# A change to a kernel

A Trainium2 kernel in raw Bass. Each change is traced through the code before it is run; then its result is given, and at the end why.

## The inputs

From the reference program:

~~~python
kernel_name = 'mk_adaln_ffn_d1_seqx_r8_fa4d2c'
_drawn_inputs = setup_inputs
def setup_inputs(seed: int=0):
    np.random.seed(seed)
    _w = jnp.asarray
    def _rec_inputs():
        import jax
        import jax.numpy as jnp
        _rk = jax.random.key(seed)
        x = -0.000125 + 0.9999 * jax.random.normal(jax.random.fold_in(_rk, 1), (128, 32, 512), jnp.float32)
        _lenS = 32 - jax.random.randint(jax.random.fold_in(_rk, 7), (128,), 0, max(1, 32 // 4) + 1, jnp.int32)
        _lenS2 = 32 - jax.random.randint(jax.random.fold_in(_rk, 8), (128,), 0, max(1, 32 // 4) + 1, jnp.int32)
        cond_128 = 0.0061147 + 1.02565 * jax.random.normal(jax.random.fold_in(_rk, 11), (128, 128), jnp.float32)
        fside_S_0 = -0.022604 + 0.987366 * jax.random.normal(jax.random.fold_in(_rk, 12), (32,), jnp.float32)
        return (x, cond_128, fside_S_0)
    x, cond_128, fside_S_0 = _rec_inputs()
    def _L0_cond_setup():
        import jax, jax.numpy as jnp
        import numpy as np
        from jax import lax
        N, C_IN, L = (32, 32, 512)
        C_OUT, K, GROUPS = (32, 9, 4)
        C_DIM, PAD, STRIDE = (128, 4, 1)
        key = jax.random.key(seed)
        k1, k2, k3, k4, k5 = jax.random.split(key, 5)
        x = jax.random.normal(k1, (N, C_IN, L), dtype=jnp.float32)
        c = jax.random.normal(k2, (N, C_DIM), dtype=jnp.float32)
        weight = jax.random.normal(k3, (C_OUT, C_IN // GROUPS, K), dtype=jnp.float32)
        c_weight = jax.random.normal(k4, (C_OUT, C_DIM), dtype=jnp.float32)
        bias = jax.random.normal(k5, (C_OUT,), dtype=jnp.float32)
        return {'x': x, 'c': c, 'weight': weight, 'c_weight': c_weight, 'bias': bias}
    _L0_cond_all = _L0_cond_setup()
    _L0_cond_in = {k: v for k, v in _L0_cond_all.items() if k in ('weight', 'c_weight')}
    del _L0_cond_all
    def _L0_ffn_setup():
        import jax, jax.numpy as jnp
        import numpy as np
        D = 512
        F = 1376
        B, S = (4, 256)
        key = jax.random.key(seed)
        k_x, k_g, k_u, k_d = jax.random.split(key, 4)
        scale = 0.02
        return {'x': jax.random.normal(k_x, (B, S, D), dtype=jnp.float32), 'W_gate': jax.random.normal(k_g, (F, D), dtype=jnp.float32) * scale, 'W_up': jax.random.normal(k_u, (F, D), dtype=jnp.float32) * scale, 'W_down': jax.random.normal(k_d, (D, F), dtype=jnp.float32) * scale}
    _L0_ffn_all = _L0_ffn_setup()
    _L0_ffn_in = {k: v for k, v in _L0_ffn_all.items() if k in ('W_gate', 'W_up', 'W_down')}
    del _L0_ffn_all
    return {'x': x, 'cond_128': cond_128, 'fside_S_0': fside_S_0, 'L0_cond_weight': _L0_cond_in['weight'], 'L0_cond_c_weight': _L0_cond_in['c_weight'], 'L0_ffn_W_gate': _L0_ffn_in['W_gate'], 'L0_ffn_W_up': _L0_ffn_in['W_up'], 'L0_ffn_W_down': _L0_ffn_in['W_down']}
def setup_inputs(seed=0):
    import zlib
    import numpy as np
    out = dict(_drawn_inputs(seed))
    spreads = {}
    factors = {}
    for name, (base, spread) in spreads.items():
        noise = np.random.default_rng([zlib.crc32(name.encode()), seed]).standard_normal(out[name].shape)
        drawn = base * np.exp(spread * noise) if base else spread * noise
        out[name] = jnp.asarray(drawn.astype(out[name].dtype))
    for name, factor in factors.items():
        out[name] = (out[name] * factor).astype(out[name].dtype)
    return out
~~~

## The kernel

This version passes the check below. Parts that the changes do not touch are left out, as marked.

~~~python
from contextlib import ExitStack
import concourse.bass as bass
from concourse import mybir
F32 = mybir.dt.float32
F32R = mybir.dt.float32r
BF16 = mybir.dt.bfloat16
ALU = mybir.AluOpType
ACT = mybir.ActivationFunctionType
P = 128
def adaln_ffn(nc, x, cond, bias, conv_w, ctx_w, w_gate, w_up, w_down, out):
    N, CH, L = x.shape
    _, CG, TAPS = conv_w.shape
    F = w_gate.shape[0]
    G = CH // CG
    PAD = TAPS // 2
    R = P // CG
    KC = L // P
    JJ = P // R
    WB = 4
    STEPS = L // R // WB
    TOK = WB * P
    OB = TOK // N
    FC = -(-F // P)
    HEAD_P = R - PAD
    HEAD0 = HEAD_P * CG
    HALO = TAPS - 1
    QN = HALO + R
    TB0 = (R - HALO) * CG
    ROW = L + PAD
    assert N == P and CG == 8 and R == 16 and KC == 4 and QN % 2 == 0 and CH * CG * TAPS == conv_w.shape[0] * conv_w.shape[1] * conv_w.shape[2]
    def width(fc):
        return min(P, F - fc * P)
    GATE, UP, DOWN = range(3)
    EC = 6
    E = 2 * EC
    PER_STEP = (1, 1, 1, 1, 1, 1, 1, 1)
    NPERM = 3
    PERM_AHEAD = 2
    NLATE = 4
    NDOWN = 2
    assert EC >= 3
    def late_before_up(f):
        return ([(DOWN, 0)] if f == 0 else []) + ([(GATE, f + 2)] if EC <= f + 2 < FC else [])
    def late_after_up(f):
        return ([(UP, f + 2)] if EC <= f + 2 < FC else []) + ([(DOWN, f + 1)] if f + 1 < FC else [])
# ... lines 46 to 48 left out
    UNITS = len(units)
    number = {unit: n for n, unit in enumerate(units)}
    def gu(v):
        return (v % 2, v // 2)
    def permuter(v):
        return "POOL" if v >= E and v % 2 == 1 else "ACT"
    def permuted(v):
        return sum(permuter(w) == permuter(v) for w in range(v + 1))
    def early_at(k):
        first = sum(PER_STEP[:k])
        return range(min(first, E), min(first + PER_STEP[k], E) if k < STEPS else E)
    with ExitStack() as ctx:
        def sb(name, shape, dt=F32, stack=ctx):
            return stack.enter_context(nc.sbuf_tensor(name, shape, dt))
        def ps(name, shape):
            return ctx.enter_context(nc.psum_tensor(name, shape, F32))
        def sem(name):
            return ctx.enter_context(nc.semaphore(name))
# ... lines 67 to 74 left out
        h_hi = sb("h_hi", [P, KC, TOK], F32R)
        h_lo = sb("h_lo", [P, KC, TOK], F32R)
        g_hi = sb("g_hi", [P, 2, TOK], F32R)
        g_lo = sb("g_lo", [P, 2, TOK], F32R)
        stage = sb("stage", [P, 2, KC, TOK])
        with ExitStack() as late:
            w_late = sb("w_late", [P, NLATE, ROW], F32, late)
            perm_late = sb("perm_late", [P, NPERM, L], F32, late)
            down_nat = sb("down_nat", [P, NDOWN, KC, P], F32, late)
        xt_hi = sb("xt_hi", [P, (2 * WB + 1) * P], F32R)
        xt_lo = sb("xt_lo", [P, (2 * WB + 1) * P], F32R)
        x_in = sb("x_in", [P, CG, P])
        x_blk = sb("x_blk", [P, WB, R, CG])
        win = sb("win", [P, JJ, P])
        head = sb("head", [P, P])
        act_f = sb("act_f", [P, TOK])
        res = sb("res", [P, OB, L])
        ctxb = sb("ctxb", [P, G, P])
        toep = sb("toep", [P, G, QN, CG])
        ta_hi = sb("ta_hi", [P, P], F32R)
        ta_lo = sb("ta_lo", [P, P], F32R)
        tb_hi = sb("tb_hi", [P, P], F32R)
        tb_lo = sb("tb_lo", [P, P], F32R)
        ident = sb("ident", [P, P])
        ctx_w_rep = res[:, 0, :].rearrange("d (g p o) -> d g p o", g=G, p=R)
        cond_nat = res[:, 1, 0:P]
        cond_t = res[:, 1, P:2 * P]
        ctx_w_nat = res[0:CH, 1, 256:384]
        conv_w_t = res[0:CG * TAPS, 1, 384:384 + 3 * CH // 2].bitcast(BF16).rearrange("k (a o) -> k a o", a=3)
        conv_w_nat = res[0:CH, 1, 432:432 + CG * TAPS]
        conv_w_rest = res[0:CG * TAPS, 2, 160:160 + 2 * CH].rearrange("k (a o) -> k a o", a=2)
        SEL_W = QN + R - 1
        select = res[0:CG * TAPS, 2, 0:CG * SEL_W // 2].bitcast(BF16).rearrange("k (s c) -> k s c", c=CG)
        bias_nat = res[0:1, 2, 320:320 + CH]
        ones = res[0:1, 2, 352:352 + P]
        bias_rep = res[0:1, 3, :].rearrange("d (g p o) -> d g p o", g=G, p=R)
        acc = ps("acc", [P, OB, L])
        gate_ps = ps("gate_ps", [P, TOK])
        up_ps = ps("up_ps", [P, TOK])
        xt_ps = ps("xt_ps", [P, WB * P])
        conv_ps = ps("conv_ps", [P, WB * P])
        small_in = sem("small_in")
        consts = sem("consts")
        setup_t = sem("setup_t")
        parts = sem("parts")
        setup_c = sem("setup_c")
        setup_mm = sem("setup_mm")
        setup_done = sem("setup_done")
        w_loaded = [sem(f"w_loaded{i}") for i in range(E)]
        late_loaded = [sem(f"late_loaded{i}") for i in range(NLATE)]
        down_loaded = [sem(f"down_loaded{i}") for i in range(NDOWN)]
        w_wrapped = sem("w_wrapped")
        w_permuted = {e: sem(f"w_permuted_{e}") for e in ("ACT", "POOL")}
        w_turned = sem("w_turned")
# ... lines 129 to 134 left out
        x_blocked = sem("x_blocked")
# ... lines 136 to 140 left out
        conv_done = sem("conv_done")
        conv_out = sem("conv_out")
        staged = [[sem(f"staged{half}_{i}") for i in range(KC)] for half in range(2)]
# ... lines 144 to 157 left out
        def weight_views(u, wgu, wd):
            kind, fc = units[u]
            w = width(fc)
            if u < E:
                bank = acc[:, u % OB, :]
            else:
                bank = (xt_ps, conv_ps)[(u - E) % 2][:]
            if kind == DOWN:
                return wd[0:w, fc, :], bank[0:w, :]
            return wgu[:, :, kind, fc * P:fc * P + w], bank.rearrange("p (i f) -> p i f", f=P)[:, :, 0:w]
        CPG = STEPS + 1
        LD = 16
        def split3(hi_w, lo_w, hi_x, lo_x):
            return ((hi_w, hi_x), (lo_w, hi_x), (hi_w, lo_x))
        def x_place(grp, i):
            return x_first[:, i - 1] if isinstance(grp, int) and i > 0 else x_in[:]
        def load_x(eng, grp, i):
            eng.dma_start(x_place(grp, i), x[:, bass.ds(grp * CG, CG), i * P:(i + 1) * P]
                          ).then_inc(x_first_loaded[i] if isinstance(grp, int) else x_loaded, LD)
        def blocks(grp, k):
            if isinstance(grp, int) and k % 2 == 1:
                return act_f[:].rearrange("n (b r c) -> n b r c", b=WB, r=R)
            return x_blk
        def copy_block(copy, grp, k):
            r0 = (k % 2) * WB * R
            copy(blocks(grp, k)[:, :, :, :], x_place(grp, k // 2)[:, :, r0:r0 + WB * R]
                 .rearrange("n c (b r) -> n b r c", r=R)).then_inc(x_blocked, 1)
        def w_nat(v):
            return w_early[:, v, :] if v < E else w_late[:, (v - E) % NLATE, :]
        def w_perm(v):
            return perm_early[:, v % NPERM, :] if v < E else perm_late[:, (v - E) % NPERM, :]
        def permute_w(eng, copy, v):
            w = width(v // 2)
            eng.wait_ge(w_wrapped, v + 1)
            if v >= E + NPERM or NPERM <= v < E:
                eng.wait_ge(w_turned, number[gu(v - NPERM)] + 1)
            elif v >= E:
                eng.wait_ge(conv_done, CPG)
            copy(w_perm(v)[0:w].rearrange("f (i p j) -> f i p j", i=KC, p=R),
                 w_nat(v)[0:w, PAD:ROW].rearrange("f (i j p) -> f i p j", i=KC, p=R)
                 ).then_inc(w_permuted[permuter(v)], 1)
        def load_w(eng, v):
            kind, fc = gu(v)
            w = width(fc)
            if v >= E + NLATE:
                eng.wait_ge(w_turned, number[gu(v - NLATE)] + 1)
            elif v == E:
                eng.wait_ge(conv_done, CPG)
            done = w_loaded[v] if v < E else late_loaded[(v - E) % NLATE]
            eng.dma_start(w_nat(v)[0:w, 0:L], (w_gate, w_up)[kind][fc * P:fc * P + w, :]).then_inc(done, LD)
        def windows(grp, i):
            if isinstance(grp, int) and i in (1, 2):
                return res[:, 2 * i - 2:2 * i, :].rearrange("p a (w n) -> p (a w) n", n=P)
            return win
        block = ctx.enter_context(nc.Block())
        @block.sync
        def _(sp):
            def stage_chunk(grp, i):
                sp.wait_ge(conv_out, CPG * grp + 2 * i + 3)
                for o in range(CG):
                    sp.dma_start(stage[:, o // OB, i, (o % OB) * P:(o % OB + 1) * P],
                                 windows(grp, i)[o:P:CG, :, :]).then_inc(staged[o // OB][i], LD)
            def load_res(blk):
                for tt in range(OB):
                    sp.dma_start(res[:, tt, :], x[:, bass.ds(blk * OB + tt, 1), :]).then_inc(res_loaded[tt], LD)
            def store_y(blk, last=False):
                for tt in range(OB):
                    sp.wait_ge(acc_free, OB * blk + tt + 1)
                    sp.dma_start(out[:, bass.ds(blk * OB + tt, 1), :], res[:, tt, :]).then_inc(y_stored[tt], LD)
                for tt in range(OB):
                    sp.wait_ge(y_stored[tt], LD * (blk + 1))
                if not last:
                    load_res(blk + 1)
            def load_down(fc):
                w = width(fc)
                if fc >= NDOWN:
                    sp.wait_ge(w_turned, number[DOWN, fc - NDOWN] + 1)
                sp.dma_start(down_nat[:, fc % NDOWN, :, 0:w], w_down[:, fc * P:fc * P + w].rearrange("(q d) f -> d q f", d=P)
                             ).then_inc(down_loaded[fc % NDOWN], LD)
            sp.dma_start(conv_w_nat, conv_w.rearrange("o c k -> o (c k)")).then_inc(small_in, LD)
            sp.dma_start(ctx_w_nat, ctx_w).then_inc(small_in, LD)
            sp.dma_start(cond_nat, cond).then_inc(small_in, LD)
            sp.dma_start(bias_nat, bias.rearrange("(a o) -> a o", a=1)).then_inc(small_in, LD)
            load_x(sp, 0, 0)
            for i in range(1, KC):
                load_w(sp, 2 * i - 2)
                load_w(sp, 2 * i - 1)
                load_x(sp, 0, i)
            for v in range(2 * KC - 2, E):
                load_w(sp, v)
            for i in range(KC):
                stage_chunk(0, i)
            for v in range(E, E + NLATE):
                load_w(sp, v)
            for half in range(2):
                sp.wait_ge(staged[half][KC - 1], LD * OB)
            for fc in range(NDOWN):
                load_down(fc)
            for i in (1, 2):
                for half in range(2):
                    sp.wait_ge(staged[half][i], LD * OB)
            load_res(0)
            for kind, fc in units[E:]:
                if kind == DOWN and fc >= NDOWN:
                    load_down(fc)
                elif kind != DOWN and 2 * fc + kind >= E + NLATE:
                    load_w(sp, 2 * fc + kind)
            sp.wait_ge(w_turned, UNITS)
            def iteration(g, conv):
                if conv:
                    sp.wait_ge(x_blocked, STEPS * (g + 1))
                    load_x(sp, g + 1, 0)
                store_y(2 * g)
                if conv:
                    for i in range(KC):
                        if i < KC - 1:
                            sp.wait_ge(x_blocked, STEPS * (g + 1) + 2 * i + 2)
                            load_x(sp, g + 1, i + 1)
                        if i == 0:
                            sp.wait_ge(h_lo_done, 2 * KC * (g + 1))
                        stage_chunk(g + 1, i)
                store_y(2 * g + 1, last=not conv)
# ... lines 280 to 283 left out
        def _(pool):
            pool.memset(ident[:], 0.0).then_inc(consts, 1)
            pool.memset(res[0:CG * TAPS, 2, 0:CG * SEL_W // 2], 0.0).then_inc(consts, 1)
            pool.memset(ones, 1.0).then_inc(consts, 1)
            pool.memset(tb_hi[:, 0:TB0].bitcast(F32), 0.0).then_inc(consts, 1)
            pool.memset(tb_lo[:, 0:TB0].bitcast(F32), 0.0).then_inc(consts, 1)
            pool.wait_ge(consts, 5)
            pool.affine_select(out=ident[:], in_=ident[:], compare_op=ALU.not_equal, fill=1.0, base=0,
                               pattern=[[-1, P]], channel_multiplier=1).then_inc(consts, 1)
            sel = select[:, R - 1:R - 1 + TAPS, :]
            pool.affine_select(out=sel, in_=sel, compare_op=ALU.not_equal, fill=1.0, base=0,
                               pattern=[[-1, TAPS], [-TAPS, CG]], channel_multiplier=1).then_inc(consts, 1)
            def block_x(grp, k):
                if isinstance(grp, int):
                    pool.wait_ge(x_first_loaded[k // 2], LD)
                elif k % 2 == 0:
                    pool.wait_ge(x_loaded, LD * (KC * (grp - 1) + k // 2 + 1))
                if not isinstance(grp, int):
                    pool.wait_ge(x_turned, STEPS * grp + k)
                elif k == 1:
                    pool.wait_ge(x_blocked, 1)
                else:
                    pool.wait_ge(x_turned, k - 1)
                pool.sem_inc(blocking, 1)
                copy_block(pool.tensor_copy, grp, k)
            def wrap_w(v):
                if v < E:
                    pool.wait_ge(w_loaded[v], LD)
                else:
                    pool.wait_ge(late_loaded[(v - E) % NLATE], LD * ((v - E) // NLATE + 1))
                w = width(v // 2)
                pool.tensor_copy(w_nat(v)[0:w, L:ROW], w_nat(v)[0:w, 0:PAD]).then_inc(w_wrapped, 1)
            for v in range(PERM_AHEAD):
                wrap_w(v)
            for k in range(STEPS + 1):
                if k < STEPS - 1:
                    block_x(0, k + 1)
                for u in early_at(k):
                    if u + PERM_AHEAD < E:
                        wrap_w(u + PERM_AHEAD)
            for v in range(E, 2 * FC):
                wrap_w(v)
                if permuter(v) == "POOL":
                    permute_w(pool, pool.tensor_copy, v)
            with pool.Fori(0, G - 1) as g:
                for k in range(STEPS):
                    block_x(g + 1, k)
        @block.tensor
        def _(pe):
            def setup_transposes():
                pe.wait_ge(consts, 7)
                pe.wait_ge(small_in, 4 * LD)
                pe.transpose(xt_ps[0:CG * TAPS, 0:CH], conv_w_nat, ident[0:CH, 0:CH])
                pe.transpose(xt_ps[:, P:P + CH], ctx_w_nat, ident[0:CH, 0:CH])
                pe.transpose(xt_ps[:, 2 * P:3 * P], cond_nat, ident[:]).then_inc(setup_t, 1)
            def setup_products():
                pe.wait_ge(setup_c, 1)
                for q in range(QN):
                    bank, at = (gate_ps, up_ps)[q // (QN // 2)], (q % (QN // 2)) * CH
                    first = QN - 1 - q
                    for n in range(3):
                        mm = pe.matmul(bank[:, at:at + CH], select[:, first:first + R, :], conv_w_t[:, n, :],
                                       start=n == 0, stop=n == 2)
                mm.then_inc(setup_mm, 1)
                for g in range(G):
                    pe.matmul(conv_ps[:, g * P:(g + 1) * P], ctx_w_rep[:, g, :, :], cond_t, start=True, stop=False)
                    mm = pe.matmul(conv_ps[:, g * P:(g + 1) * P], bias_rep[:, g, :, :], ones, start=False, stop=True)
                mm.then_inc(setup_mm, 1)
            def turn_x(grp, k):
                pe.wait_ge(x_blocked, STEPS * grp + k + 1)
                if isinstance(grp, int) and k == 0:
                    pe.wait_ge(setup_c, 1)
                else:
                    pe.wait_ge(xt_lo_done, STEPS * grp + k)
                for b in range(WB):
                    mm = pe.transpose(xt_ps[:, b * P:(b + 1) * P], blocks(grp, k)[:, b, :, :], ident[:])
                mm.then_inc(x_turned, 1)
            def conv_head(grp):
                pe.wait_ge(t_lo_done, grp + 1)
                pe.wait_ge(xt_lo_done, STEPS * grp + 1)
                if isinstance(grp, int):
                    pe.wait_ge(setup_done, 2)
                else:
                    pe.wait_ge(conv_out, CPG * grp)
                passes = split3(tb_hi, tb_lo, xt_hi, xt_lo)
                for n, (t, v) in enumerate(passes):
                    mm = pe.matmul(conv_ps[:, 0:P], t[:], v[:, 0:P], start=n == 0, stop=n == 2)
                mm.then_inc(conv_done, 1)
            def conv_step(grp, k):
                pe.wait_ge(conv_out, CPG * grp + k + 1)
                at = (k % 2) * WB * P
                for n, (t, v) in enumerate(split3(ta_hi, ta_lo, xt_hi, xt_lo)):
                    pe.matmul(conv_ps[:], t[:], v[:, at:at + WB * P], start=n == 0, stop=False)
                cols = (WB if k < STEPS - 1 else WB - 1) * P
                for n, (t, v) in enumerate(split3(tb_hi, tb_lo, xt_hi, xt_lo)):
# ... lines 379 to 382 left out
                    mm = pe.matmul(conv_ps[:, 0:cols], t[:], v[:, at + P:at + P + cols], start=False, stop=n == 2)
                mm.then_inc(conv_done, 1)
            def turn_w(u):
                kind, fc = units[u]
# ... lines 387 to 392 left out
                elif u == E + 1:
                    pe.wait_ge(conv_out, CPG)
                elif u >= OB:
                    pe.wait_ge(w_lo_done, u - OB + 1)
                if kind == DOWN:
                    pe.wait_ge(down_loaded[fc % NDOWN], LD * (fc // NDOWN + 1))
                    for dq in range(KC):
                        mm = pe.transpose(bank[:, dq * P:(dq + 1) * P], down_nat[:, fc % NDOWN, dq, 0:w], ident[:])
                else:
                    v = 2 * fc + kind
                    pe.wait_ge(w_permuted[permuter(v)], permuted(v))
                    for i in range(KC):
                        mm = pe.transpose(bank[:, i, :], w_perm(v)[0:w, i * P:(i + 1) * P], ident[0:w, 0:w])
                mm.then_inc(w_turned, 1)
            def product(bank, which, f, chunks=range(KC), fresh_at=None, last_read=False, new_w=False):
                w = width(f)
                if new_w:
                    pe.wait_ge(w_lo_done, number[which, f] + 1)
                for i in chunks:
# ... lines 412 to 416 left out
                    if last_read and i < KC - 1:
                        mm.then_inc(h_read, 1)
                return mm
            def down(t, blk, half, f, new_w=False):
                pe.wait_ge(g_lo_done, t + 1)
                if new_w:
                    pe.wait_ge(w_lo_done, number[DOWN, f] + 1)
                w = width(f)
                for tt in range(OB):
                    if f == 0 and not new_w:
                        pe.wait_ge(acc_free, OB * blk - OB + tt + 1)
                    at = slice(tt * P, (tt + 1) * P)
                    for n, (gs, wt) in enumerate(((g_hi, wd_hi), (g_hi, wd_lo), (g_lo, wd_hi))):
                        mm = pe.matmul(acc[:, tt, :], gs[0:w, (half * FC + f) % 2, at], wt[0:w, f, :], start=f == 0 and n == 0, stop=f == FC - 1 and n == 2)
                    if f == FC - 1 and tt < OB - 1:
                        mm.then_inc(y_done, 1)
                mm.then_inc(g_read, 1)
            setup_transposes()
            turn_x(0, 0)
            setup_products()
            for k in range(STEPS):
                if k < STEPS - 1:
                    turn_x(0, k + 1)
                for u in early_at(k):
                    turn_w(u)
                if k == 0:
# ... lines 443 to 447 left out
            product(up_ps, UP, 0, range(KC - 1), new_w=True)
            product(gate_ps, GATE, 0, [KC - 1], fresh_at=0).then_inc(gate_done, 1)
            product(up_ps, UP, 0, [KC - 1]).then_inc(up_done, 1)
            def ffn_block(g, half, conv, new_w=False):
                blk = 2 * g + half
                for f in range(FC):
# ... lines 454 to 467 left out
                    if more:
                        pe.wait_ge(g_done, t + 1)
                        product(up_ps, UP, nf, last_read=nf == FC - 1, new_w=new_w and nf > 0).then_inc(up_done, 1)
                    if new_w:
                        for unit in late_after_up(f):
# ... lines 473 to 483 left out
        @block.scalar
        def _(act):
            def hi(dst, src):
                return act.activation(dst, src, ACT.Copy)
            def split_toep(grp):
                if isinstance(grp, int):
                    act.wait_ge(setup_done, 1)
                else:
                    act.wait_ge(conv_done, CPG * grp)
                hi(ta_hi[:], toep[:, bass.ds(grp, 1), HALO:QN, :])
                hi(tb_hi[:, TB0:P], toep[:, bass.ds(grp, 1), 0:HALO, :]).then_inc(t_hi_done, 1)
            def split_x(grp, k):
                if k >= 2:
                    act.wait_ge(conv_done, CPG * grp + k)
                elif not isinstance(grp, int):
                    act.wait_ge(conv_done, CPG * grp)
                act.wait_ge(x_turned, STEPS * grp + k + 1)
                at = (k % 2) * WB * P
                last = hi(xt_hi[:, at:at + WB * P], xt_ps[:])
                if k % 2 == 0 and k > 0:
                    last = hi(xt_hi[:, 2 * WB * P:], xt_ps[:, 0:P])
                last.then_inc(xt_hi_done, 1)
            def split_w(u):
                act.wait_ge(w_turned, u + 1)
                dst, src = weight_views(u, wgu_hi, wd_hi)
                hi(dst, src).then_inc(w_hi_done, 1)
            def split_h(grp, half, first=False):
                blk = 2 * grp + half
                for i in range(KC):
                    act.wait_ge(staged[half][i], LD * OB * (grp + 1))
                    if first:
                        pass
                    elif i < KC - 1:
                        act.wait_ge(h_read, (KC - 1) * (blk - 1) + i + 1)
                    else:
                        act.wait_ge(up_done, FC * blk)
                    hi(h_hi[:, i, :], stage[:, half, i, :]).then_inc(h_hi_done, 1)
            def sigmoid(s, f, first=False):
                act.wait_ge(gate_done, s + 1)
                if not first:
                    act.wait_ge(g_lo_done, s)
                w = width(f)
                act.activation(act_f[0:w, :], gate_ps[0:w, :], ACT.Sigmoid).then_inc(sig_done, 1)
            def split_g(s, f, slot, unused=False):
                act.wait_ge(g_done, s + 1)
                if not unused:
                    act.wait_ge(g_read, s - 1)
                w = width(f)
                hi(g_hi[0:w, slot, :], act_f[0:w, :]).then_inc(g_hi_done, 1)
            def weights(u):
                if u + PERM_AHEAD < E:
                    permute_w(act, hi, u + PERM_AHEAD)
                split_w(u)
            act.wait_ge(consts, 7)
            act.activation(head[0:1, 0:1], ones[0:1, 0:1], ACT.Sigmoid)
            act.wait_ge(x_first_loaded[0], LD)
            copy_block(hi, 0, 0)
            split_x(0, 0)
            for v in range(PERM_AHEAD):
                permute_w(act, hi, v)
            split_toep(0)
            for k in range(STEPS):
# ... lines 546 to 553 left out
            split_g(0, 0, 0, unused=True)
            def ffn_block(g, half, conv, new_w=False):
                for f in range(FC):
                    s, nf = (2 * g + half) * FC + f + 1, (f + 1) % FC
# ... lines 558 to 577 left out
            with act.Fori(0, G - 1) as g:
                ffn_block(g, 1, True)
                ffn_block(g + 1, 0, True)
            ffn_block(G - 1, 1, False)
        @block.vector
        def _(dve):
            def lo(dst, src, hi_part):
                return dve.tensor_tensor(dst, src, hi_part.bitcast(F32), ALU.subtract)
            def turn_small():
                dve.wait_ge(setup_t, 1)
                for n in range(3):
                    rest = xt_ps[0:CG * TAPS, 0:CH] if n == 0 else conv_w_rest[:, n - 1, :]
                    dve.tensor_copy(conv_w_t[:, n, :], rest).then_inc(parts, 1)
                    if n < 2:
                        dve.wait_ge(parts, 2 * n + 1)
                        dve.tensor_tensor(conv_w_rest[:, n, :], rest, conv_w_t[:, n, :], ALU.subtract).then_inc(parts, 1)
                        dve.wait_ge(parts, 2 * n + 2)
                dve.tensor_copy(cond_t, xt_ps[:, 2 * P:3 * P])
                dve.tensor_copy(ctx_w_rep, xt_ps[:, P:P + CH].rearrange("d (g a o) -> d g a o", g=G, a=1)
                                .broadcast_to([P, G, R, CG]))
                dve.wait_ge(small_in, 4 * LD)
                dve.tensor_copy(bias_rep, bias_nat.rearrange("d (g a o) -> d g a o", g=G, a=1)
                                .broadcast_to([1, G, R, CG])).then_inc(setup_c, 1)
            def read_toep():
                dve.wait_ge(setup_mm, 1)
                for n, bank in enumerate((gate_ps, up_ps)):
                    q0 = n * (QN // 2)
                    last = dve.tensor_copy(toep[:, :, q0:q0 + QN // 2, :],
                                           bank[:, 0:QN // 2 * CH].rearrange("p (q g o) -> p g q o", g=G, o=CG))
                last.then_inc(setup_done, 1)
            def read_ctx():
                dve.wait_ge(setup_mm, 2)
                dve.tensor_copy(ctxb[:].rearrange("p g n -> p (g n)"), conv_ps[:]).then_inc(setup_done, 1)
            def split_toep(grp):
                if isinstance(grp, int):
                    dve.wait_ge(setup_done, 1)
                dve.wait_ge(t_hi_done, grp + 1)
                lo(ta_lo[:].rearrange("p (q o) -> p q o", o=CG), toep[:, bass.ds(grp, 1), HALO:QN, :],
                   ta_hi[:].rearrange("p (q o) -> p q o", o=CG))
                lo(tb_lo[:, TB0:P], toep[:, bass.ds(grp, 1), 0:HALO, :], tb_hi[:, TB0:P]).then_inc(t_lo_done, 1)
            def split_x(grp, k):
                dve.wait_ge(xt_hi_done, STEPS * grp + k + 1)
                at = (k % 2) * WB * P
                last = lo(xt_lo[:, at:at + WB * P], xt_ps[:], xt_hi[:, at:at + WB * P])
                if k % 2 == 0 and k > 0:
                    last = lo(xt_lo[:, 2 * WB * P:], xt_ps[:, 0:P], xt_hi[:, 2 * WB * P:])
                last.then_inc(xt_lo_done, 1)
            def split_w(u):
                dve.wait_ge(w_hi_done, u + 1)
                dst, src = weight_views(u, wgu_lo, wd_lo)
                hi_part, _ = weight_views(u, wgu_hi, wd_hi)
                lo(dst, src, hi_part).then_inc(w_lo_done, 1)
            def read_head(grp):
                if isinstance(grp, int):
                    dve.wait_ge(setup_done, 2)
                dve.wait_ge(conv_done, CPG * grp + 1)
                dve.tensor_tensor(head[HEAD0:P, :], conv_ps[HEAD0:P, 0:P], ctxb[HEAD0:P, bass.ds(grp, 1), :],
                                  ALU.add).then_inc(conv_out, 1)
            def read_conv(grp, k):
                i = k // 2
                for half in range(2):
                    if k % 2 == 0 and isinstance(grp, int):
                        if i == KC - 1:
                            dve.wait_ge(staged[half][0], LD * OB)
                    elif k % 2 == 0 and i > 0:
                        dve.wait_ge(staged[half][i - 1], LD * OB * (grp + 1))
                    elif k % 2 == 0:
                        dve.wait_ge(staged[half][KC - 1], LD * OB * grp)
                dve.wait_ge(conv_done, CPG * grp + k + 2)
                to = windows(grp, i)
                w0, n = (k % 2) * WB, WB if k < STEPS - 1 else WB - 1
                last = dve.tensor_tensor(to[:, w0:w0 + n, :], conv_ps[:, 0:n * P].rearrange("p (w n) -> p w n", w=n),
                                         ctxb[:, bass.ds(grp, 1), :].broadcast_to([P, n, P]), ALU.add)
                if k == STEPS - 1:
                    dve.tensor_tensor(to[0:HEAD0, JJ - 1, :], conv_ps[0:HEAD0, n * P:(n + 1) * P],
                                      ctxb[0:HEAD0, bass.ds(grp, 1), :], ALU.add)
                    dve.wait_ge(conv_out, CPG * grp + 1)
                    last = dve.tensor_copy(to[HEAD0:P, JJ - 1, :], head[HEAD0:P, :])
                last.then_inc(conv_out, 1)
            def split_h(blk, half):
                for i in range(KC):
                    dve.wait_ge(h_hi_done, KC * blk + i + 1)
                    lo(h_lo[:, i, :], stage[:, half, i, :], h_hi[:, i, :]).then_inc(h_lo_done, 1)
            def silu(s, f):
                dve.wait_ge(sig_done, s + 1)
                w = width(f)
                dve.tensor_tensor(act_f[0:w, :], gate_ps[0:w, :], act_f[0:w, :], ALU.mult).then_inc(silu_done, 1)
            def gated(s, f):
                dve.wait_ge(up_done, s + 1)
                dve.wait_ge(silu_done, s + 1)
                w = width(f)
                dve.tensor_tensor(act_f[0:w, :], up_ps[0:w, :], act_f[0:w, :], ALU.mult).then_inc(g_done, 1)
            def split_g(s, f, slot):
                dve.wait_ge(g_hi_done, s + 1)
                w = width(f)
                lo(g_lo[0:w, slot, :], act_f[0:w, :], g_hi[0:w, slot, :]).then_inc(g_lo_done, 1)
            def add_residual(blk):
                for tt in range(OB):
                    dve.wait_ge(res_loaded[tt], LD * (blk + 1))
                    if tt < OB - 1:
                        dve.wait_ge(y_done, (OB - 1) * blk + tt + 1)
                    else:
                        dve.wait_ge(g_read, FC * (blk + 1))
                    dve.tensor_tensor(res[:, tt, :], acc[:, tt, :], res[:, tt, :], ALU.add).then_inc(acc_free, 1)
            turn_small()
            split_x(0, 0)
            read_toep()
            split_toep(0)
            read_ctx()
            for k in range(STEPS):
                if k < STEPS - 1:
                    split_x(0, k + 1)
                for u in early_at(k):
                    split_w(u)
                if k == 0:
# ... lines 693 to 699 left out
            split_g(0, 0, 0)
            def ffn_block(g, half, conv, new_w=False):
                blk = 2 * g + half
                for f in range(FC):
# ... lines 704 to 730 left out
_INS = ["x", "cond_128", "fside_S_0", "L0_cond_weight", "L0_cond_c_weight", "L0_ffn_W_gate", "L0_ffn_W_up", "L0_ffn_W_down"]
def kernel(**inputs):
# ... lines 733 to 737 left out
    for name in _INS:
        a = np.ascontiguousarray(inputs[name])
        arrays[f"in_{name}"] = a
        args.append(nc.dram_tensor(f"in_{name}", a.shape, mybir.dt.from_np(a.dtype), kind="ExternalInput").ap())
    args.append(nc.dram_tensor("out_y", inputs["x"].shape, F32, kind="ExternalOutput").ap())
# ... lines 743 to 746 left out
~~~

## The check

Each version is built for the chip and then run in the instruction-level simulator with its race detector on. The run must end, and the outputs must be finite and agree with the reference within bounds. A version can fail by a data race, a semaphore race, a deadlock, NaN or inf, wrong values, a read of memory that it has not written, or a refusal by the build. The simulator fills memory that was never written with NaN and refuses most reads of bytes that still belong to an earlier tile.

## Change 1, to the kernel above

~~~diff
--- before.py
+++ after.py
@@ -78,9 +78,9 @@
         g_lo = sb("g_lo", [P, 2, TOK], F32R)
         stage = sb("stage", [P, 2, KC, TOK])
         with ExitStack() as late:
+            down_nat = sb("down_nat", [P, NDOWN, KC, P], F32, late)
             w_late = sb("w_late", [P, NLATE, ROW], F32, late)
             perm_late = sb("perm_late", [P, NPERM, L], F32, late)
-            down_nat = sb("down_nat", [P, NDOWN, KC, P], F32, late)
         xt_hi = sb("xt_hi", [P, (2 * WB + 1) * P], F32R)
         xt_lo = sb("xt_lo", [P, (2 * WB + 1) * P], F32R)
         x_in = sb("x_in", [P, CG, P])
@@ -90,6 +90,7 @@
         act_f = sb("act_f", [P, TOK])
         res = sb("res", [P, OB, L])
         ctxb = sb("ctxb", [P, G, P])
+        bias_col = sb("bias_col", [P, G, 1])
         toep = sb("toep", [P, G, QN, CG])
         ta_hi = sb("ta_hi", [P, P], F32R)
         ta_lo = sb("ta_lo", [P, P], F32R)
@@ -117,9 +118,14 @@
         consts = sem("consts")
         setup_t = sem("setup_t")
         parts = sem("parts")
-        setup_c = sem("setup_c")
-        setup_mm = sem("setup_mm")
-        setup_done = sem("setup_done")
+        ctx_w_ready = sem("ctx_w_ready")
+        cond_ready = sem("cond_ready")
+        conv_w_ready = sem("conv_w_ready")
+        ctx_mm = sem("ctx_mm")
+        toep_mm = sem("toep_mm")
+        bias_out = sem("bias_out")
+        ctx_done = sem("ctx_done")
+        toep_done = sem("toep_done")
         w_loaded = [sem(f"w_loaded{i}") for i in range(E)]
         late_loaded = [sem(f"late_loaded{i}") for i in range(NLATE)]
         down_loaded = [sem(f"down_loaded{i}") for i in range(NDOWN)]
@@ -191,8 +197,6 @@
             eng.wait_ge(w_wrapped, v + 1)
             if v >= E + NPERM or NPERM <= v < E:
                 eng.wait_ge(w_turned, number[gu(v - NPERM)] + 1)
-            elif v >= E:
-                eng.wait_ge(conv_done, CPG)
             copy(w_perm(v)[0:w].rearrange("f (i p j) -> f i p j", i=KC, p=R),
                  w_nat(v)[0:w, PAD:ROW].rearrange("f (i j p) -> f i p j", i=KC, p=R)
                  ).then_inc(w_permuted[permuter(v)], 1)
@@ -201,20 +205,20 @@
             w = width(fc)
             if v >= E + NLATE:
                 eng.wait_ge(w_turned, number[gu(v - NLATE)] + 1)
-            elif v == E:
-                eng.wait_ge(conv_done, CPG)
             done = w_loaded[v] if v < E else late_loaded[(v - E) % NLATE]
             eng.dma_start(w_nat(v)[0:w, 0:L], (w_gate, w_up)[kind][fc * P:fc * P + w, :]).then_inc(done, LD)
         def windows(grp, i):
             if isinstance(grp, int) and i in (1, 2):
                 return res[:, 2 * i - 2:2 * i, :].rearrange("p a (w n) -> p (a w) n", n=P)
+            if isinstance(grp, int) and i == 0:
+                return x_in
             return win
         block = ctx.enter_context(nc.Block())
         @block.sync
         def _(sp):
-            def stage_chunk(grp, i):
+            def stage_chunk(grp, i, channels=range(CG)):
                 sp.wait_ge(conv_out, CPG * grp + 2 * i + 3)
-                for o in range(CG):
+                for o in channels:
                     sp.dma_start(stage[:, o // OB, i, (o % OB) * P:(o % OB + 1) * P],
                                  windows(grp, i)[o:P:CG, :, :]).then_inc(staged[o // OB][i], LD)
             def load_res(blk):
@@ -230,7 +234,9 @@
                     load_res(blk + 1)
             def load_down(fc):
                 w = width(fc)
-                if fc >= NDOWN:
+                if fc < NDOWN:
+                    sp.wait_ge(conv_done, CPG)
+                else:
                     sp.wait_ge(w_turned, number[DOWN, fc - NDOWN] + 1)
                 sp.dma_start(down_nat[:, fc % NDOWN, :, 0:w], w_down[:, fc * P:fc * P + w].rearrange("(q d) f -> d q f", d=P)
                              ).then_inc(down_loaded[fc % NDOWN], LD)
@@ -246,21 +252,19 @@
             for v in range(2 * KC - 2, E):
                 load_w(sp, v)
             for i in range(KC):
-                stage_chunk(0, i)
-            for v in range(E, E + NLATE):
-                load_w(sp, v)
-            for half in range(2):
-                sp.wait_ge(staged[half][KC - 1], LD * OB)
+                stage_chunk(0, i, range(OB))
             for fc in range(NDOWN):
                 load_down(fc)
-            for i in (1, 2):
-                for half in range(2):
+            for i in range(KC):
+                stage_chunk(0, i, range(OB, CG))
+            for half in range(2):
+                for i in range(KC):
                     sp.wait_ge(staged[half][i], LD * OB)
             load_res(0)
             for kind, fc in units[E:]:
                 if kind == DOWN and fc >= NDOWN:
                     load_down(fc)
-                elif kind != DOWN and 2 * fc + kind >= E + NLATE:
+                elif kind != DOWN:
                     load_w(sp, 2 * fc + kind)
             sp.wait_ge(w_turned, UNITS)
             def iteration(g, conv):
@@ -336,23 +340,28 @@
                 pe.transpose(xt_ps[0:CG * TAPS, 0:CH], conv_w_nat, ident[0:CH, 0:CH])
                 pe.transpose(xt_ps[:, P:P + CH], ctx_w_nat, ident[0:CH, 0:CH])
                 pe.transpose(xt_ps[:, 2 * P:3 * P], cond_nat, ident[:]).then_inc(setup_t, 1)
-            def setup_products():
-                pe.wait_ge(setup_c, 1)
+            def ctx_products():
+                pe.wait_ge(ctx_w_ready, 1)
+                pe.wait_ge(cond_ready, 1)
+                for g in range(G):
+                    pe.matmul(conv_ps[:, g * P:(g + 1) * P], ctx_w_rep[:, g, :, :], cond_t, start=True, stop=True)
+                    mm = pe.matmul(up_ps[:, g:g + 1], bias_rep[:, g, :, :], ones[:, 0:1], start=True, stop=True)
+                mm.then_inc(ctx_mm, 1)
+            def toep_products():
+                pe.wait_ge(conv_w_ready, 1)
+                pe.wait_ge(bias_out, 1)
                 for q in range(QN):
                     bank, at = (gate_ps, up_ps)[q // (QN // 2)], (q % (QN // 2)) * CH
                     first = QN - 1 - q
                     for n in range(3):
                         mm = pe.matmul(bank[:, at:at + CH], select[:, first:first + R, :], conv_w_t[:, n, :],
                                        start=n == 0, stop=n == 2)
-                mm.then_inc(setup_mm, 1)
-                for g in range(G):
-                    pe.matmul(conv_ps[:, g * P:(g + 1) * P], ctx_w_rep[:, g, :, :], cond_t, start=True, stop=False)
-                    mm = pe.matmul(conv_ps[:, g * P:(g + 1) * P], bias_rep[:, g, :, :], ones, start=False, stop=True)
-                mm.then_inc(setup_mm, 1)
+                mm.then_inc(toep_mm, 1)
             def turn_x(grp, k):
                 pe.wait_ge(x_blocked, STEPS * grp + k + 1)
                 if isinstance(grp, int) and k == 0:
-                    pe.wait_ge(setup_c, 1)
+                    pe.wait_ge(conv_w_ready, 1)
+                    pe.wait_ge(cond_ready, 1)
                 else:
                     pe.wait_ge(xt_lo_done, STEPS * grp + k)
                 for b in range(WB):
@@ -362,7 +371,7 @@
                 pe.wait_ge(t_lo_done, grp + 1)
                 pe.wait_ge(xt_lo_done, STEPS * grp + 1)
                 if isinstance(grp, int):
-                    pe.wait_ge(setup_done, 2)
+                    pe.wait_ge(ctx_done, 1)
                 else:
                     pe.wait_ge(conv_out, CPG * grp)
                 passes = split3(tb_hi, tb_lo, xt_hi, xt_lo)
@@ -432,8 +441,9 @@
                         mm.then_inc(y_done, 1)
                 mm.then_inc(g_read, 1)
             setup_transposes()
+            ctx_products()
             turn_x(0, 0)
-            setup_products()
+            toep_products()
             for k in range(STEPS):
                 if k < STEPS - 1:
                     turn_x(0, k + 1)
@@ -487,7 +497,7 @@
                 return act.activation(dst, src, ACT.Copy)
             def split_toep(grp):
                 if isinstance(grp, int):
-                    act.wait_ge(setup_done, 1)
+                    act.wait_ge(toep_done, 1)
                 else:
                     act.wait_ge(conv_done, CPG * grp)
                 hi(ta_hi[:], toep[:, bass.ds(grp, 1), HALO:QN, :])
@@ -536,6 +546,10 @@
                 split_w(u)
             act.wait_ge(consts, 7)
             act.activation(head[0:1, 0:1], ones[0:1, 0:1], ACT.Sigmoid)
+            act.wait_ge(setup_t, 1)
+            hi(cond_t, xt_ps[:, 2 * P:3 * P])
+            hi(bias_rep, bias_nat.rearrange("d (g a o) -> d g a o", g=G, a=1).broadcast_to([1, G, R, CG])
+               ).then_inc(cond_ready, 1)
             act.wait_ge(x_first_loaded[0], LD)
             copy_block(hi, 0, 0)
             split_x(0, 0)
@@ -583,34 +597,36 @@
         def _(dve):
             def lo(dst, src, hi_part):
                 return dve.tensor_tensor(dst, src, hi_part.bitcast(F32), ALU.subtract)
-            def turn_small():
+            def copy_ctx_w():
                 dve.wait_ge(setup_t, 1)
+                dve.tensor_copy(ctx_w_rep, xt_ps[:, P:P + CH].rearrange("d (g a o) -> d g a o", g=G, a=1)
+                                .broadcast_to([P, G, R, CG])).then_inc(ctx_w_ready, 1)
+            def split_conv_w():
                 for n in range(3):
                     rest = xt_ps[0:CG * TAPS, 0:CH] if n == 0 else conv_w_rest[:, n - 1, :]
-                    dve.tensor_copy(conv_w_t[:, n, :], rest).then_inc(parts, 1)
+                    last = dve.tensor_copy(conv_w_t[:, n, :], rest)
                     if n < 2:
+                        last.then_inc(parts, 1)
                         dve.wait_ge(parts, 2 * n + 1)
                         dve.tensor_tensor(conv_w_rest[:, n, :], rest, conv_w_t[:, n, :], ALU.subtract).then_inc(parts, 1)
                         dve.wait_ge(parts, 2 * n + 2)
-                dve.tensor_copy(cond_t, xt_ps[:, 2 * P:3 * P])
-                dve.tensor_copy(ctx_w_rep, xt_ps[:, P:P + CH].rearrange("d (g a o) -> d g a o", g=G, a=1)
-                                .broadcast_to([P, G, R, CG]))
-                dve.wait_ge(small_in, 4 * LD)
-                dve.tensor_copy(bias_rep, bias_nat.rearrange("d (g a o) -> d g a o", g=G, a=1)
-                                .broadcast_to([1, G, R, CG])).then_inc(setup_c, 1)
+                last.then_inc(conv_w_ready, 1)
+            def read_ctx():
+                dve.wait_ge(ctx_mm, 1)
+                dve.tensor_copy(bias_col[:, :, 0], up_ps[:, 0:G]).then_inc(bias_out, 1)
+                dve.wait_ge(bias_out, 1)
+                dve.tensor_tensor(ctxb[:], conv_ps[:].rearrange("p (g n) -> p g n", g=G),
+                                  bias_col[:].broadcast_to([P, G, P]), ALU.add).then_inc(ctx_done, 1)
             def read_toep():
-                dve.wait_ge(setup_mm, 1)
+                dve.wait_ge(toep_mm, 1)
                 for n, bank in enumerate((gate_ps, up_ps)):
                     q0 = n * (QN // 2)
                     last = dve.tensor_copy(toep[:, :, q0:q0 + QN // 2, :],
                                            bank[:, 0:QN // 2 * CH].rearrange("p (q g o) -> p g q o", g=G, o=CG))
-                last.then_inc(setup_done, 1)
-            def read_ctx():
-                dve.wait_ge(setup_mm, 2)
-                dve.tensor_copy(ctxb[:].rearrange("p g n -> p (g n)"), conv_ps[:]).then_inc(setup_done, 1)
+                last.then_inc(toep_done, 1)
             def split_toep(grp):
                 if isinstance(grp, int):
-                    dve.wait_ge(setup_done, 1)
+                    dve.wait_ge(toep_done, 1)
                 dve.wait_ge(t_hi_done, grp + 1)
                 lo(ta_lo[:].rearrange("p (q o) -> p q o", o=CG), toep[:, bass.ds(grp, 1), HALO:QN, :],
                    ta_hi[:].rearrange("p (q o) -> p q o", o=CG))
@@ -629,20 +645,19 @@
                 lo(dst, src, hi_part).then_inc(w_lo_done, 1)
             def read_head(grp):
                 if isinstance(grp, int):
-                    dve.wait_ge(setup_done, 2)
+                    dve.wait_ge(ctx_done, 1)
                 dve.wait_ge(conv_done, CPG * grp + 1)
                 dve.tensor_tensor(head[HEAD0:P, :], conv_ps[HEAD0:P, 0:P], ctxb[HEAD0:P, bass.ds(grp, 1), :],
                                   ALU.add).then_inc(conv_out, 1)
             def read_conv(grp, k):
                 i = k // 2
                 for half in range(2):
-                    if k % 2 == 0 and isinstance(grp, int):
-                        if i == KC - 1:
-                            dve.wait_ge(staged[half][0], LD * OB)
-                    elif k % 2 == 0 and i > 0:
+                    if k % 2 == 0 and i > 0 and not isinstance(grp, int):
                         dve.wait_ge(staged[half][i - 1], LD * OB * (grp + 1))
-                    elif k % 2 == 0:
+                    elif k % 2 == 0 and not isinstance(grp, int):
                         dve.wait_ge(staged[half][KC - 1], LD * OB * grp)
+                if k == 0 and isinstance(grp, int):
+                    dve.wait_ge(x_blocked, 2)
                 dve.wait_ge(conv_done, CPG * grp + k + 2)
                 to = windows(grp, i)
                 w0, n = (k % 2) * WB, WB if k < STEPS - 1 else WB - 1
@@ -679,11 +694,12 @@
                     else:
                         dve.wait_ge(g_read, FC * (blk + 1))
                     dve.tensor_tensor(res[:, tt, :], acc[:, tt, :], res[:, tt, :], ALU.add).then_inc(acc_free, 1)
-            turn_small()
+            copy_ctx_w()
+            split_conv_w()
+            read_ctx()
             split_x(0, 0)
             read_toep()
             split_toep(0)
-            read_ctx()
             for k in range(STEPS):
                 if k < STEPS - 1:
                     split_x(0, k + 1)
~~~

### Trace

1. The diff, hunk by hunk.
- `late` stack: `down_nat` is now first, then `w_late`, `perm_late`. The stack closes, so `xt_hi` onward reuse these bytes.
- New `bias_col` [P, 4, 1].
- `setup_c`, `setup_mm`, `setup_done` are replaced by eight semaphores.
- `permute_w` and `load_w` lose their `conv_done >= CPG` waits.
- `windows(0, 0)` becomes `x_in`.
- `stage_chunk` takes `channels`.
- `load_down` waits `conv_done >= CPG` for `fc < NDOWN`.
- SP order: half 0 staged, `load_down`, half 1 staged, all `staged` waits, `load_res(0)`, then every late load.
- PE: `ctx_products` (`conv_ps`, `up_ps[:, g]`), `toep_products`, new waits in `turn_x` and `conv_head`.
- ScalarE: the `cond_t` copy out of `xt_ps` and the `bias_rep` copy.
- VectorE: `copy_ctx_w`, `split_conv_w`, a new `read_ctx`, and changed waits in `read_conv`.

Deciding lines in `conv_step`, `ffn_block`, `product`, `turn_w` and `units` are partly left out; nothing below rests on them.

2. Constants. CH=32, L=512, CG=8, TAPS=9, G=4, R=16, JJ=8, STEPS=8, TOK=512, OB=4, FC=11, QN=24, ROW=516, CPG=9, E=12. `xt_ps` is [128, 512] fp32, which is 2 KiB per partition: exactly one bank.

3. Who touches `xt_ps` after the setup transposes? The last PE transpose carries `.then_inc(setup_t, 1)`. Two engines are released by that one increment.
- VectorE: `dve.wait_ge(setup_t, 1)`, then `tensor_copy(ctx_w_rep, xt_ps[:, P:P + CH]...)`, columns 128 to 160 on 128 partitions. Next comes `split_conv_w`, where n=0 reads `xt_ps[0:72, 0:32]` twice (the copy and the subtract).
- ScalarE: `act.wait_ge(setup_t, 1)`, then `hi(cond_t, xt_ps[:, 2 * P:3 * P])`, columns 256 to 384 on 128 partitions.

Does any semaphore order the ScalarE read against the VectorE reads? ScalarE's earlier wait is `consts >= 7`, from Pool. It does not wait on `ctx_w_ready` or `conv_w_ready`. VectorE waits only on `setup_t` and its own `parts` until `ctx_mm`; it never waits on `cond_ready`. Before the change all these reads were in `turn_small`, on VectorE alone.

The Trainium skill, "PSUM — Partial Sum Buffer", states that two engines on the same bank and quadrant at once raise a collision error, reads against reads included, and at disjoint columns too. Both reads cover all four quadrants of one bank. This is an unordered pair of accesses to one PSUM bank, lacking an order on every schedule.

4. The overwrite of `xt_ps` by `turn_x(0, 0)`. It waits `conv_w_ready >= 1` and `cond_ready >= 1`. `ctx_products`, earlier on PE, waited `ctx_w_ready >= 1`, attached to the `ctx_w_rep` copy. `conv_w_ready` sits on the n=2 copy, issued after `parts >= 4`, so both n=0 PSUM reads are complete. `cond_ready` sits on the `bias_rep` copy, which follows the `cond_t` copy in ScalarE's queue; that queue is strict FIFO by the PSUM page already named. The overwrite is covered.

5. `bias_nat` read on ScalarE. The `small_in` wait is dropped. PE waited `small_in >= 64` before the transposes that raise `setup_t`, and ScalarE waits on `setup_t`. All four DMAs, 4 × 16, have landed by then.

6. `ctx_products`. For g=0..3 a matmul writes `conv_ps[:, 128g:128g+128]`, and one with K=1, M=128, N=1 writes `up_ps[:, g]`. Every matmul has `start=True, stop=True`, so nothing accumulates and cleared bits lose no data. `bias_rep` and `cond_t` are covered by `cond_ready`; `ones` by `consts >= 7`. The one-column fp32 output fits a bank; the Trainium skill does not say whether the build restricts a one-column fp32 matmul.

7. `read_ctx`. After `ctx_mm >= 1` it copies `up_ps[:, 0:4]` to `bias_col`, waits `bias_out >= 1` for its own write, then adds with a single PSUM input. `toep_products` rewrites `up_ps` only after `bias_out >= 1`. While VectorE reads `conv_ps`, PE writes `xt_ps`, `gate_ps` and `up_ps`, other banks. `conv_head(0)` rewrites `conv_ps` after `ctx_done >= 1`. The sum equals the old accumulation up to rounding.

Is there a cycle? `ctx_products` needs only `ctx_w_ready` and `cond_ready`, both raised from `setup_t`. `turn_x(0, 0)` needs `x_blocked >= 1` from ScalarE's `copy_block`, which waits on a DMA. VectorE's `split_x(0, 0)` follows `read_ctx`, which needs only `ctx_mm`. No cycle appears.

8. `windows(0, 0) = x_in`, shape [128, 8, 128] like `win`. `x_in` holds chunk 0 of x, read by block 0 (ScalarE) and block 1 (Pool, after `x_blocked >= 1`). `read_conv(0, 0)` waits `x_blocked >= 2`. Pool issues block 2 only after `x_turned >= 1`; block 2 can finish with block 1 only behind it on Pool, and `conv_done >= 2` is waited as well. The write follows both reads. The later `load_x(sp, 1, 0)` comes after SP has waited on all eight `staged` semaphores at 64. `win` now serves only i=3 in group 0, so the removed `staged[half][0]` wait has nothing left to guard.

9. The new aliasing, in bytes per partition from the start of the late stack.
- `down_nat` 0 to 4096, `w_late` 4096 to 12352 (4 × 2064), `perm_late` 12352 to 18496.
- `xt_hi` 0 to 4608, `xt_lo` to 9216, `x_in` to 13312, `x_blk` to 15360, `win` to 19456.

`down_nat` lies on `xt_hi` only. `load_down(0)` and `load_down(1)` wait `conv_done >= 9`, the last read of `xt_hi` in group 0. `w_late` lies on `xt_hi`, `xt_lo` and `x_in`; its loads now follow the `staged` waits, and `stage_chunk(0, 3)` waited `conv_out >= 9`. `perm_late` lies on `x_in`, `x_blk` and `win`; `permute_w(v)` waits `w_wrapped >= v + 1`, which follows `late_loaded`, hence the same `staged` waits. For v=12..15 `load_w` has no wait; v=16 waits the turn of unit v=12, and v=21 that of v=17. Both removed waits are replaced by this chain. Group 1 loads wait `w_turned >= UNITS`.

10. Staging counts. Each `staged[half][i]` still receives four DMAs, 64 per group: o=0..3 for half 0, o=4..7 for half 1. `load_res(0)` overwrites `res`, which holds windows 1 and 2, after both halves are staged. Half 1 staging is issued before the late loads, so it cannot stall behind them.

11. Weighing. Steps 4 to 10 close on printed waits, with the one-column matmul left as a small doubt at build time. Step 3 does not close: ScalarE's `cond_t` copy and VectorE's `ctx_w_rep` and `conv_w_t` reads hit bank `xt_ps` with no semaphore between them, released by the same increment, in the setup phase before anything else could fail. The forecast is a PSUM bank conflict reported as a data race; the version would pass only if the detector lets two readers share a bank.

Verdict before the run: it fails with a data race (chance of passing: 27 in 100).

### Result

The version failed with a data race.

~~~text
PsumBankConflict: PSUM bank conflict (core 0): Activation READ(xt_ps) and the earlier DVE READ(xt_ps) both use PSUM bank 6, partitions 0-31, and nothing orders them: the earlier instruction is DVE instruction #2 and engine Activation is only synchronized with DVE instructions through #0.
Prior Instruction I-3648 : DVE TensorCopy out=[dt.bfloat16@res_set+1792:[[4096, 72], [1, 32]]] in=[dt.float32@xt_ps_set:[[512, 72], [1, 32]]]  update:S[parts]++1
Current Instruction I-3028 : ACT Activation wait:S[setup_t]>=1 out=[dt.float32@res_set+640:[[2048, 128], [1, 128]]] in=[dt.float32@xt_ps_set+256:[[512, 128], [1, 128]], 0, 1, 0] func=ActivationFunctionType.Copy 
~~~

## Trying a fix

Step 3 found this: Activation's `cond_t` read and DVE instruction #2, the n=0 `conv_w_t` copy, share `xt_ps`, bank 6. ScalarE must follow VectorE's last setup read of that bank, the n=0 subtract, which raises `parts` to 2; waiting there keeps the copy on ScalarE.

~~~diff
--- before.py
+++ after.py
@@ -548,4 +548,5 @@
             act.activation(head[0:1, 0:1], ones[0:1, 0:1], ACT.Sigmoid)
             act.wait_ge(setup_t, 1)
+            act.wait_ge(parts, 2)
             hi(cond_t, xt_ps[:, 2 * P:3 * P])
             hi(bias_rep, bias_nat.rearrange("d (g a o) -> d g a o", g=G, a=1).broadcast_to([1, G, R, CG])
~~~

At `parts >= 2` the `ctx_w_rep` copy and both n=0 reads are complete, and VectorE reaches `read_ctx` without needing ScalarE, so no cycle arises. The third `parts` increment follows VectorE's own wait for 2, so no semaphore race arises. The remaining risk is a hidden second fault: late loads of v=12 to 15 now follow unit order, and left-out ScalarE permutes may come earlier and deadlock. A pass is more likely than not. Chance of passing: 77 in 100.

The patched version passed the check.

The run confirms that one wait closes the conflict and that no second fault follows in the simulator; the patched version was not run on a chip. The patch cures the fault and gives up the overlap of the `cond_t` copy with VectorE's setup reads of `xt_ps`, which was the fault itself. "ScalarE must follow" is too strong: the reverse order, or a bank of its own for that transpose, would also do. The feared deadlock rested on left-out lines; this run met none.

## Why change 1 failed

The rule that decides the case is the one on bank collisions in the Trainium skill, "PSUM — Partial Sum Buffer": two engines must not access one bank and quadrant at once, even as readers of disjoint columns. Before the change, `turn_small` kept these reads on VectorE alone.

By that page a chip is harmed whenever the reads overlap in time: a collision error, status 1004, and mostly wrong data for the readers, near the edge of the overlap even without the error.

The trace in hindsight. The verdict before the run was right, by the real cause, which step 3 found. Step 1 said that nothing below rests on the left-out lines, which is false: step 9 uses `number` and `UNITS`, both built from `units`, whose definition is not printed. For the same reason step 11 is wrong that steps 4 to 10 close on printed waits. In step 3, "all four quadrants" holds for the `ctx_w_rep` pair; the copy that the message names covers 72 partitions, or three quadrants. Step 8 has block 1 "behind" block 2 on Pool; block 1 comes first there.

The result settles step 11's doubt: the detector refuses two unordered readers on one bank. The patched version keeps the one-column matmul, so the build accepts it (step 6), and keeps `windows(0, 0) = x_in` and the new aliasing, which the simulator accepts. Step 9's offsets recount correctly but assumed unpadded, stack-ordered allocation, and its chain of waits assumed the left-out `units` order.

To carry over. When a PSUM read is moved to another engine, list every other engine's access to the same bank and quadrant in that window, reads at disjoint columns included, and look for a chain of semaphores that orders them, or use a separate bank or quadrant. A shared wait on the producer does not order the two readers.
